# A change to a kernel

A Trainium2 kernel in raw Bass. Each change is traced through the code before it is run; then its result is given, and at the end why.

## The inputs

From the reference program:

~~~python
kernel_name = 'mk_xattn_ffn_d2_seqx_r4_a936d3'
~~~

The reference program's inputs, by name, type and shape:

~~~text
x: float32 [8, 256, 512]
ctx_2048: float32 [8, 256, 512]
mask_Bx1x2048_fk1: float32 [8, 1, 512]
mask_BxSx4224_bf0: bool [8, 256, 1056]
L0_xattn_Wq: float32 [256, 256]
L0_xattn_bq: float32 [256]
L0_xattn_Wk: float32 [256, 256]
L0_xattn_bk: float32 [256]
L0_xattn_Wv: float32 [256, 256]
L0_xattn_bv: float32 [256]
L0_ffn_weight1: bfloat16 [1408, 512]
L0_ffn_weight2: bfloat16 [1408, 512]
L0_ffn_weight3: bfloat16 [512, 1408]
L1_xattn_wq: float32 [512, 512]
L1_xattn_wk: float32 [512, 512]
L1_xattn_wv: float32 [512, 512]
L1_xattn_wo: float32 [512, 512]
L1_ffn_w1: float32 [1408, 512]
L1_ffn_w2: float32 [1408, 512]
L1_ffn_w3: float32 [512, 1408]
~~~

## The kernel

This version passes the check below. Parts that the changes do not touch are left out, as marked.

~~~python
from contextlib import ExitStack
import concourse.bass as bass
from concourse import mybir
F32 = mybir.dt.float32
BF16 = mybir.dt.bfloat16
FP16 = mybir.dt.float16
ALU = mybir.AluOpType
ACT = mybir.ActivationFunctionType
AX = mybir.AxisListType
P = 128
B = 8
S = 256
D = 512
F = 1408
DK = D // P
SK = S // P
FK = F // P
# ... lines 18 to 34 left out
BLOCKS = F * D // QB
BPP = BLOCKS // P
SP_P = 88
ROUND = 1.5 * 2.0 ** 23
XS = 1024.0
HS = 64.0
def wait(eng, sem, value):
    if isinstance(value, int) and value <= 0:
        return
    eng.wait_ge(sem, value)
# ... lines 45 to 50 left out
class Chain:
    def __init__(self, eng, sem, base=0):
        self.eng, self.sem, self.base, self.n = eng, sem, base, 0
    def __call__(self, instruction):
        instruction.then_inc(self.sem, 1)
        self.n += 1
        self.eng.wait_ge(self.sem, self.base + self.n)
def make_tools(nc, ctx):
    def sb(name, shape, dt):
        return ctx.enter_context(nc.sbuf_tensor(name, shape, dt))
    def ps(name, shape, dt=F32):
        return ctx.enter_context(nc.psum_tensor(name, shape, dt))
    def sem(name):
        return ctx.enter_context(nc.semaphore(name))
    return sb, ps, sem
def weights_block(nc, keep, dram, A):
    early = ExitStack()
    sb, ps, sem = make_tools(nc, early)
    keep["early"] = early
    keep["x_early"] = sb("x_early", [P, 3 * SK * D], F32)
# ... lines 71 to 76 stand in the diff
    sb, ps, sem = make_tools(nc, scope)
    WIDE = BPP * QB
    UNIT = WIDE // 4
    UB = BPP // 4
    UNITS = 12
    CHUNKS = ((0, 512), (512, 448), (960, 448))
# ... lines 83 to 98 left out
    pM = ps("pM", [P, D])
    pt = pV[:].bitcast(BF16)
# ... lines 101 to 113 left out
    rep = sb("block_scale", [P, 3, BPP], BF16)
# ... lines 115 to 117 left out
    top = sb("centred_peak", [SP_P, 6], F32)
    qf = sb("qf", [SP_P, 6], BF16)
# ... lines 120 to 149 left out
    PEAKS = [(0, 0, UB), (0, UB, BPP), (1, 0, BPP // 2), (1, BPP // 2, BPP), (2, 0, BPP // 2), (2, BPP // 2, BPP)]
# ... lines 151 to 302 left out
        step = Chain(dve, chain)
# ... lines 304 to 395 left out
    keep["weights"] = {
        "scope": scope, "sync": sync, "gpsimd": gpsimd, "scalar": scalar, "tensor": tensor, "vector": vector,
# ... lines 398 to 403 stand in the diff
    return x, xn
def head_attention_block(nc, keep, dram, A):
    W = keep["weights"]
    with ExitStack() as ctx:
        ctx.enter_context(W["scope"])
        sb, ps, sem = make_tools(nc, ctx)
# ... lines 410 to 416 left out
        halfpow = sb("halfpow", [P, SK], F32)
# ... lines 418 to 425 stand in the diff
        mv = sb("mv", [P, SK, 2], F32)
        rstd = sb("rstd", [P, SK], F32)
        mrow = sb("mrow", [P, D], F32)
# ... lines 429 to 437 stand in the diff
        vst = sb("vst", [P, DK, S], F32)
# ... lines 439 to 445 left out
        O = W["O"]
# ... lines 447 to 457 stand in the diff
        pV, pM = W["pV"], W["pM"]
        mk, mr = xres[0:B, 0, :], xres[0:B, 1, :]
        rowq = Qs[0:B].rearrange("p g h t -> p (g h) t")[:, 0:MASK_ROWS, :]
        rowk = Ks[0:B].rearrange("p g h t -> p (g h) t")[:, 0:MASK_ROWS + 3, :]
        names = ("w_in const_ln x_in  cx_in cx_read xr_in xr_read out_done out_store ln_stat ln_var ln_rstd ln_done "
# ... lines 463 to 469 stand in the diff
        filled = [sem(f"filled{i}") for i in range(NG)]
        maxrow = [sem(f"maxrow{i}") for i in range(NG)]
        x_t = A["x"].rearrange("b (k p) d -> b p k d", p=P)
# ... lines 473 to 477 left out
        MISC = {
            (0, 0): [("q", 0, 1), ("k", 0, 1)], (0, 1): [("nm", 1, 0), None], (0, 2): [("t", 3, -1), None],
            (0, 3): [("o", 0, -1), ("o", 1, -1)],
            (1, 0): [("q", 1, 1), ("k", 1, 1)], (1, 1): [("nm", 2, 0), None], (1, 2): [("t", 0, 0), None],
# ... lines 482 to 488 stand in the diff
            if kind == "mask":
# ... lines 490 to 498 left out
            if kind == "rep":
# ... lines 500 to 505 stand in the diff
        def row_units(b, g, c):
# ... lines 507 to 520 left out
        def _(sp):
# ... lines 522 to 548 left out
            def fill(b, g):
# ... lines 550 to 554 left out
                for m in (3, 2, 1):
# ... lines 556 to 559 left out
                    sp.dma_start(Qs[rows, g, :, :].rearrange("p h t -> p (h t)"),
                                 part.unsqueeze(0).broadcast_to([m, HD, G * D])).then_inc(filled[g], 16)
# ... lines 562 to 564 left out
                sp.dma_start(Qs[MASK_ROW:MAX_ROW, g, :, :],
# ... lines 566 to 571 stand in the diff
            sp.wait_ge(s["mask_done"], 1)
# ... lines 573 to 580 left out
# ... lines 581 to 595 stand in the diff
# ... lines 596 to 598 left out
                if not first:
                    sp.wait_ge(s["out_done"], 2 * b + 1)
                    sp.dma_start(x1_t[b - 1], xres[:]).then_inc(s["out_store"], 16)
                if not last:
                    store_parts(b + 1, 1)
# ... lines 604 to 617 stand in the diff
        def _(pe):
            held = []
            def run(kind, i, n):
                if kind == "x":
                    pe.wait_ge(s["max_done"], 64 * B)
                    pe.wait_ge(s["ln_done"], 2 * B + 2)
# ... lines 624 to 626 left out
                            x = nc.tensor.transpose(turned2[:, k // 2, c:c + P], xn2[:, t, P * k:P * (k + 1)], keep["identf"][:])
# ... lines 628 to 667 left out
                elif kind == "rep":
                    pe.wait_ge(s["rep_peaked"], 1)
                    for w in range(2):
                        x = nc.tensor.matmul(pM[0:1, P * w:P * w + SP_P], rep_top[:, w:w + 1],
                                             keep["identf"][0:SP_P, 0:SP_P], start=True, stop=True)
                    x.then_inc(s["rep_turned"], 1)
                elif kind == "one":
# ... lines 675 to 680 stand in the diff
                        x = nc.tensor.transpose(pM[:, P * tt:P * (tt + 1)], O[:, tt, P * i:P * (i + 1)],
                                                keep["identf"][:])
# ... lines 683 to 719 left out
            def body(b, first, last, ending):
                for g in range(NG):
                    for c in range(DK):
                        nb, ng, u0, next_one = row_units(b, g, c)
                        jobs = MISC.get((g, c), [None, None])
                        for half in range(2):
                            for j in (2 * half, 2 * half + 1):
                                column_scores(b, g, c, j)
                                if not (last and next_one):
                                    row_scores(nb, ng, u0 + j)
                            if half == 0:
                                if c:
                                    values(b, g, c - 1)
                                elif g:
                                    values(b, g - 1, DK - 1)
                                elif not first:
                                    values(b - 1, NG - 1, DK - 1)
                            if present(jobs[half], first, last):
                                kind, i, ahead = jobs[half]
                                run(kind, i, b + ahead)
                            if last and (g, c) in LAST and LAST[g, c][half]:
                                run(*LAST[g, c][half])
# ... lines 742 to 780 left out
            def body(b, first, last, ending):
                for g in range(NG):
                    for c in range(DK):
                        exps(b, g, c, 0)
                        if c == 0:
                            if g:
                                av_evac(b, g - 1)
                            elif not first:
                                av_evac(b - 1, NG - 1)
                            if g < 2 and not last:
                                q_evac(b + 1, g, (0,))
                        if c == 1:
                            if g < NG - 1:
                                nm_evac(b, g + 1)
                            elif not last:
                                nm_evac(b + 1, 0)
                        exps(b, g, c, 1)
                        if c == 0 and g < 2 and not last:
                            q_evac(b + 1, g, (1,))
                        if last and (g, c) == (3, 0):
                            act.wait_ge(s["x_turned"], 1)
                            nc.scalar.activation(xh.rearrange("p k t -> p (k t)"), turned2.rearrange("p a b -> p (a b)"),
                                                 ACT.Copy, scale=XS).then_inc(s["x_high"], 1)
# ... lines 804 to 884 left out
            def body(b, first, last, ending):
                for g in range(NG):
                    if not last and g < 2:
                        split(b + 1, g, (0,))
                    if g < NG - 1:
                        max_rows(b, g + 1)
                    elif not last:
                        max_rows(b + 1, 0)
                    if g < NG - 1:
                        value_group(b, g + 1)
                    elif not last:
                        value_group(b + 1, 0)
                    if not last and g < 2:
                        split(b + 1, g, (1,))
                    if g == 2 and not ending:
                        ln_pow(b + 2)
                    if g >= 2 and last:
                        ln_pow(B + g - 2)
            over_sequences(body)
        @block.vector
        def _(dve):
# ... lines 906 to 915 left out
            def dense_norm(h):
# ... lines 917 to 927 left out
                if h:
                    dve.wait_ge(s["x_turned"], 1)
                for k in range(SK):
                    nc.vector.tensor_scalar(xn2[:, k, :], x2[:, h, k, :], mv[:, k, 0:1], rstd[:, k:k + 1],
                                            ALU.subtract, ALU.mult).then_inc(s["ln_done"], 1)
            def dense_low():
                dve.wait_ge(s["x_high"], 1)
# ... lines 935 to 940 stand in the diff
                nc.vector.tensor_reduce(rep_top, rep_rows, AX.X, ALU.max,
                                        apply_absolute_value=True).then_inc(s["rep_peaked"], 1)
            def scale_power():
                step = Chain(dve, s["scale_chain"])
                dve.wait_ge(s["rep_turned"], 1)
                turned = pM[0:1, 0:2 * P].rearrange("p (w j) -> p w j", w=2)
                nc.vector.tensor_reduce(rep_two, turned[:, :, 0:SP_P], AX.X, ALU.max).then_inc(s["rep_read"], 1)
# ... lines 948 to 991 left out
            def v_evac(b, i):
                dve.wait_ge(s["v_pe"], 2 * b + i + 1)
                if i == 0:
                    wait(dve, s["vt_ready"], 4 * b)
                for k in range(2):
                    x = nc.vector.tensor_tensor(vst[:, 2 * i + k, :], pM[:, S * k:S * (k + 1)], bv[:], ALU.add)
                    x.then_inc(s["v_dve"] if k else s["dch"], 1)
# ... lines 999 to 1029 left out
                    nc.vector.tensor_scalar(bq4[:], bq[:], 0.25, None, ALU.mult).then_inc(s["bias"], 1)
# ... lines 1031 to 1042 left out
            def body(b, first, last, ending):
                for g in range(NG):
                    for c in range(DK):
                        nb, ng, u0, next_one = row_units(b, g, c)
                        for half in range(2):
# ... lines 1048 to 1056 left out
                            if g == 0 and c == 3 and not first:
                                residual(b - 1, (half,))
                            if last and half:
                                if (g, c) == (2, 0):
# ... lines 1061 to 1076 stand in the diff
                            context_peak(b + 1)
# ... lines 1078 to 1082 left out
def dense_block(nc, keep, dram, A, out):
    with ExitStack() as ctx:
        ctx.enter_context(keep["early"])
        sb, ps, sem = make_tools(nc, ctx)
        UNIT = FK * D // 4
# ... lines 1088 to 1098 left out
        hid0 = sb("hid0", [P, 2, FK, S], FP16)
# ... lines 1100 to 1104 left out
        thr = sb("threshold", [P, 3], F32)
# ... lines 1106 to 1111 stand in the diff
        v = [att[:, 4 + h].bitcast(FP16).rearrange("p (r k d) -> p r k d", r=2, d=D) for h in range(2)]
# ... lines 1113 to 1132 stand in the diff
        rinv = sb("rinv", [P, SK], F32)
        bank = [ps(f"double{i}", [P, 2, D]) for i in range(4)]
        const = sem("const2")
        x_in, stored = keep["x_in"], keep["out_store"]
        raw_in = {n: sem(f"raw_{n}_in") for n in WAT}
# ... lines 1138 to 1150 stand in the diff
        made = sem("made")
        act_did = sem("act_did")
        dve_did = sem("dve_did")
        ln_var = sem("ln_var2")
        ln_rstd = sem("ln_rstd2")
        ln_done = sem("ln_done2")
# ... lines 1157 to 1160 left out
        wf_summed = [sem(f"wf_summed{i}") for i in range(2)]
# ... lines 1162 to 1170 left out
        JOBS = (ups(0, 0) + [("turn", 0, 1, 0), ("down", 0, 0, 0)] + ups(0, 1)
                + [("turn", 1, 0, 0), ("down", 0, 1, 0), ("k", 1, 0, 0), ("q", 1, 0, 0), ("v", 1, 0, 0), ("turn", 1, 1, 0),
                   ("s", 1, 0, 0), ("k", 1, 1, 0), ("q", 1, 1, 0), ("pt", 1, 0, 0), ("v", 1, 1, 0), ("s", 1, 1, 0),
                   ("av", 1, 0, 0), ("pt", 1, 1, 0), ("wo", 1, 0, 0), ("av", 1, 1, 0),
                   ("turn", 2, 0, 0), ("wo", 1, 1, 0)]
                + ups(2, 0) + [("turn", 2, 1, 0), ("down", 2, 0, 0)] + ups(2, 1)
# ... lines 1177 to 1189 left out
        def made_at(it, n):
            return N * it + n + 1
# ... lines 1192 to 1195 left out
        def find(kind, l, h, i=0):
            return JOBS.index((kind, l, h, i))
# ... lines 1198 to 1206 left out
        flt = [A["f1w1t"].rearrange("(k p) f -> p k f", p=P), A["f1w2t"].rearrange("(k p) f -> p k f", p=P),
               A["f1w3t"].rearrange("(k p) f -> p k f", p=P)]
# ... lines 1209 to 1219 stand in the diff
        def runs(n):
# ... lines 1221 to 1223 left out
            lo, hi = UNIT * c, UNIT * (c + 1)
# ... lines 1225 to 1246 left out
        def _(sp):
            sp.wait_ge(stored, 16 * B + 16)
            for n in WAT:
                sp.dma_start(raw[n].rearrange("p (k e) -> p k e", e=D),
# ... lines 1251 to 1263 stand in the diff
            def ternary_chunks():
                for n in range(CHUNKS):
# ... lines 1266 to 1279 left out
            def body(it, last=False):
                load_context(it, 0)
                load_context(it, 1)
                if isinstance(it, int) and it == 0:
                    ternary_chunks()
                else:
                    load_context(it, 2)
                    load_context(it, 3)
                for h in range(2):
                    sp.wait_ge(dve_did, dve_at(it, find("down", 2, h)) - (last and h == 1))
                    sp.dma_start(o_dst[2 * it + h], x[:, h]).then_inc(x_out[h], 16)
                    sp.wait_ge(x_out[h], 16 * (it + 1))
                    if not last:
                        sp.dma_start(x[:, h], x_src[2 * it + 2 + h]).then_inc(x_in[h], 16)
# ... lines 1294 to 1298 left out
        def _(pe):
# ... lines 1300 to 1313 left out
                        y = nc.tensor.transpose(ps_[:, k // 2, c:c + P], xn[:, t, P * k:P * (k + 1)], keep["identf"][:])
                return y
            def product(it, job, ps_):
# ... lines 1317 to 1400 left out
                pe.wait_ge(act_did, act_at(it, find("av", 1, h)))
                for q, keep_ in ((0, (0, 1)), (1, (0,))):
                    if q:
                        pe.wait_ge(dve_did, dve_at(it, find("av", 1, h)))
                    for t in range(SK):
                        for k in range(DK):
                            for r in keep_:
# ... lines 1408 to 1434 stand in the diff
            body(B // 2 - 1, True)
        @block.scalar
        def _(act):
            def part(it, n, job, count):
                kind, l, h, i = job
                src = bank[n % 4]
                act.wait_ge(made, count)
# ... lines 1442 to 1444 left out
                elif kind == "up":
                    m = UPS[i][1]
                    wait(act, dve_did, dve_at(it, n) - 1)
                    y = nc.scalar.activation(th[:, 0:m, :], src[:, 0:m, 0:S], ACT.Tanh, scale=0.5 / XS)
                elif kind in ("q", "k", "v", "pt", "av"):
                    y = nc.scalar.activation(halves(kind, h, 0), flat, ACT.Copy, scale=by(kind))
                else:
# ... lines 1452 to 1464 stand in the diff
            def context_high(it, i):
                dst, c = context(i)
                act.wait_ge(stage_in[i % 2], 16 * (2 * it + i // 2 + 1))
                nc.scalar.activation(dst[:, 0].rearrange("p a b -> p (a b)"), stage[i % 2][:], ACT.Copy,
                                     scale=scale[:, c:c + 1]).then_inc(ctx_high, 1)
            def magnitudes(n):
                t, c = n // 4, n % 4
                act.wait_ge(wf_in[n % 2], chunk_loads(n, 0))
                nc.scalar.activation(f1[t][:, UNIT * c:UNIT * (c + 1)], wf[n % 2], ACT.Abs,
                                     accum_out=asum[:, t, c:c + 1]).then_inc(wf_summed[n % 2], 1)
            act.wait_ge(stored, 16 * B + 16)
            def body(it, last=False):
                for n, job in enumerate(JOBS):
                    if acts(job) and not (last and job == ("turn", 0, 0, 0)):
                        part(it, n, job, made_at(it, n))
                    if isinstance(it, int) and it == 0 and n in SUM_AFTER:
                        magnitudes(SUM_AFTER.index(n))
                    if isinstance(it, int) and it == 0 and n in SPLIT_AFTER:
                        weight_high(SPLIT_AFTER[n])
                    if isinstance(it, int) and it == 0 and n == 15:
                        act.wait_ge(w_low, 4)
                    if n in CONTEXT_AFTER:
                        context_high(it, CONTEXT_AFTER.index(n))
# ... lines 1488 to 1504 left out
        def _(dve):
            def norm(it, l, h, step):
                idx = ln_index(it, l, h)
                if l == 0:
                    dve.wait_ge(x_in[h], 16 * (it + 1))
                for k in range(SK):
                    x_ = nc.vector.bn_stats(st[:, k, :], x[:, h, k, :])
                step(x_)
                carry()
                for k in range(SK):
                    x_ = nc.vector.bn_aggr(mv[:, k, :], st[:, k, :])
                step(x_)
                nc.vector.tensor_scalar(mv[:, :, 1], mv[:, :, 1], LN_EPS, None, ALU.add).then_inc(ln_var, 1)
                dve.wait_ge(ln_rstd, idx + 1)
                order = [(0, 0), (0, 1), (1, 0), (1, 1), (2, 0), (2, 1)]
                p = order.index((l, h))
                if p:
                    wait(dve, made, turn_count("made", it, *order[p - 1]))
                else:
                    wait(dve, made, turn_count("made", it, 2, 1) - N if not isinstance(it, int) or it else 0)
                for k in range(SK):
                    nc.vector.tensor_scalar(xn[:, k, :], x[:, h, k, :], mv[:, k, 0:1], rstd[:, k:k + 1],
                                            ALU.subtract, ALU.mult).then_inc(ln_done, 1)
            def part(it, n, job, count, acount, step):
# ... lines 1529 to 1536 left out
                elif kind == "up":
# ... lines 1538 to 1550 left out
                    else:
                        step(nc.vector.scalar_tensor_tensor(ga[:, 0:m], th[:, 0:m], 1.0, b_, ALU.add, ALU.mult))
                        step(nc.vector.tensor_scalar(hid1[:, 0, f0:f0 + m, :], ga[:, 0:m], 0.5 * HS / XS, None, ALU.mult))
                        nc.vector.scalar_tensor_tensor(hid1[:, 1, f0:f0 + m, :], ga[:, 0:m], 0.5 * HS / XS,
                                                       hid1[:, 0, f0:f0 + m, :], ALU.mult,
                                                       ALU.subtract).then_inc(dve_did, 1)
                elif kind == "down":
                    dve.wait_ge(made, count)
                    s_ = hid_scale[:, 1:2] if l == 0 else 1.0 / HS
                    nc.vector.scalar_tensor_tensor(x[:, h].rearrange("p a b -> p (a b)"), flat, s_,
                                                   x[:, h].rearrange("p a b -> p (a b)"), ALU.mult,
                                                   ALU.add).then_inc(dve_did, 1)
# ... lines 1563 to 1569 stand in the diff
                                                   ALU.subtract).then_inc(dve_did, 1)
# ... lines 1571 to 1610 stand in the diff
                nc.vector.scalar_tensor_tensor(wat[n][:, 1].rearrange("p k e -> p (k e)"), raw[n], scale[:, i:i + 1],
                                               wat[n][:, 0].rearrange("p k e -> p (k e)"), ALU.mult,
                                               ALU.subtract).then_inc(w_low, 1)
            def context_low(it, i):
                dst, c = context(i)
                dve.wait_ge(ctx_high, 4 * it + i + 1)
# ... lines 1617 to 1626 stand in the diff
                step(nc.vector.tensor_scalar(nthr[:], thr[:], -1.0, None, ALU.mult))
            def ternary(n, step):
# ... lines 1629 to 1682 stand in the diff
        "rep": nc.dram_tensor("scr_rep", (3, BLOCKS), BF16, kind="Internal").ap(),
        "rowq": nc.dram_tensor("scr_rowq", (B, MASK_ROWS, D), BF16, kind="Internal").ap(),
        "rowk": nc.dram_tensor("scr_rowk", (B, MASK_ROWS + 3, D), BF16, kind="Internal").ap(),
        "q": nc.dram_tensor("scr_q", (B, 3, S, D), BF16, kind="Internal").ap(),
        "k": nc.dram_tensor("scr_k", (B, 3, S, D), BF16, kind="Internal").ap(),
        "x1": nc.dram_tensor("scr_x1", (B, S, D), F32, kind="Internal").ap(),
    }
    with ExitStack() as ctx:
        sb, ps, sem = make_tools(nc, ctx)
        keep = {
            "identf": sb("identf", [P, P], F32),
            "identb": sb("identb", [P, P], BF16),
            "f0": [sb("f0w1", [P, DK, F], BF16), sb("f0w2", [P, DK, F], BF16), sb("f0w3", [P, FK, D], BF16)],
            "f1": [sb("f1w1", [P, DK, F], BF16), sb("f1w2", [P, DK, F], BF16), sb("f1w3", [P, FK, D], BF16)],
        }
# ... lines 1698 to 1724 left out
    arrays, A = {}, {}
# ... lines 1726 to 1728 left out
        A[name] = nc.dram_tensor(f"in_{name}", a.shape, mybir.dt.from_np(a.dtype), kind="ExternalInput").ap()
# ... lines 1730 to 1733 left out
~~~

## The check

Each version is built for the chip and then run in the instruction-level simulator with its race detector on. The run must end, and the outputs must be finite and agree with the reference within bounds. A version can fail by a data race, a semaphore race, a deadlock, NaN or inf, wrong values, a read of memory that it has not written, or a refusal by the build. The simulator fills memory that was never written with NaN and refuses most reads of bytes that still belong to an earlier tile. The race detector takes semaphore waits and drains, with what follows from them, as order. Queue order serves between TensorE's matmuls and transposes, except in the row-tile case below; on another engine it does not order a compute instruction's write after an earlier compute instruction's read, whatever the distance. It also counts as data races, when nothing orders them, two engines on one PSUM bank and 32-partition quadrant, reads included; two matmuls from different row tiles of one tiling mode into one bank and quadrant; and two Pool instructions in which different Q7 cores both read or both write the same 16 partitions, the cores being counted from each operand's start partition. A wait on an engine's compute instruction covers its earlier compute instructions. Most reads of SBUF or PSUM bytes last written under another tensor's name are refused, padding included.

## Change 1, to the kernel above

~~~diff
--- before.py
+++ after.py
@@ -71,6 +71,7 @@
     keep["x_parts"] = sb("x_parts", [P, 2, DK, S], FP16)
     keep["hid_scale"] = sb("hid_scale", [P, 2], F32)
     keep["ctx_top"] = sb("ctx_top", [P, B], F32)
+    keep["att_scales"] = sb("att_scales", [P, 16], F32)
     keep["x_in"] = [sem(f"x_in2_{h}") for h in range(2)]
     keep["out_store"] = sem("out_store")
     scope = ExitStack()
@@ -398,6 +399,10 @@
         "prob": prob, "O": O, "U": U, "level": acc, "pV": pV, "pM": pM, "turns": len(turns), "turned_act": turned_act, "unit_dve": unit_dve, "units": UNITS,
         "d_used": d_used, "a_used": a_used, "d_steps": ND * UNITS, "a_steps": NA * UNITS, "const_b": const_b,
     }
+WAT = ("k", "v", "q", "o")
+def attention_scales_of(keep):
+    t = keep["att_scales"]
+    return t[:, 0:6], t[:, 6:12], t[:, 12:14], t[:, 14:15], t[:, 15:16]
 def early_tiles(keep):
     x = keep["x_early"][:, 0:2 * SK * D].rearrange("p (h k d) -> p h k d", h=2, d=D)
     xn = keep["x_early"][:, 2 * SK * D:3 * SK * D].rearrange("p (k d) -> p k d", d=D)
@@ -418,8 +423,8 @@
         pjunk = sb("pjunk", [P, 64], F32)
         vjunk = sb("vjunk", [P, 64], F32)
         start_junk = sb("start_junk", [P, 2], F32)
-        xin = sb("xin", [P, SK, D], F32)
-        cx = sb("cx", [P, SK, D], F32)
+        inputs = sb("inputs", [P, 2, SK, D], F32)
+        xin, cx = inputs[:, 0], inputs[:, 1]
         xres = sb("xres", [P, SK, D], F32)
         tgt = sb("tgt", [P, SK, D], F32)
         st = sb("st", [P, SK, 6], F32)
@@ -429,9 +434,11 @@
         mall = sb("mall", [B, D], F32)
         mcol = sb("mcol", [P, DK, B], F32)
         msrc = sb("msrc", [P, DK], F32)
-        qf = [sb(f"qf{i}", [P, D], F32) for i in range(2)]
-        qr = sb("qr", [P, D], F32)
-        qp = [sb(f"qp{i}", [P, 3, D], BF16) for i in range(2)]
+        splits = sb("splits", [P, 6 * D], F32)
+        qf = [splits[:, D * i:D * (i + 1)] for i in range(2)]
+        qr = splits[:, 2 * D:3 * D]
+        qp = [splits[:, 3 * D + 3 * D // 2 * i:3 * D + 3 * D // 2 * (i + 1)].bitcast(BF16).rearrange("p (r t) -> p r t", r=3)
+              for i in range(2)]
         Qs = sb("Qs", [STACK, NG, G, D], BF16)
         Ks = sb("Ks", [STACK, NG, G, D], BF16)
         prob = W["prob"]
@@ -447,11 +454,19 @@
         x2, xn2 = early_tiles(keep)
         xh, xl = keep["x_parts"][:, 0], keep["x_parts"][:, 1]
         hid_scale, ctx_top = keep["hid_scale"], keep["ctx_top"]
-        rep_rows = xin[0:SP_P, 0, 0:P].bitcast(BF16).rearrange("p (w j) -> p w j", w=2)
-        one_row = xin[0:1, 0, P:2 * P]
-        rep_top = xin[0:SP_P, 1, 0:2]
-        rep_two = xin[0:1, 1, 2:4]
-        hid_one = xin[0:1, 1, 4:5]
+        rep_rows = tgt[0:SP_P, 0, 0:P].bitcast(BF16).rearrange("p (w j) -> p w j", w=2)
+        one_row = tgt[0:1, 0, P:2 * P]
+        ones5 = tgt[0:5, 0, 2 * P:3 * P]
+        rep_top = tgt[0:SP_P, 1, 0:2]
+        rep_two = tgt[0:1, 1, 2:4]
+        hid_one = tgt[0:1, 1, 4:5]
+        tops = tgt[:, 1, 8:13]
+        top5 = tgt[0:5, 1, 16:17]
+        diag5 = tgt[0:5, 1, 24:29]
+        bound = tgt[:, 1, 32:37]
+        inv = tgt[:, 1, 40:46]
+        scale, unscale, kv_scale, s_scale, o_scale = attention_scales_of(keep)
+        raw = [inputs[:].rearrange("p a k d -> p (a k d)"), splits[:, 0:4 * D]]
         turned2 = W["level"][0][:, 0:2, :]
         level = [W["level"][i][:, c, :] for i in range(2) for c in range(3)]
         pA, pB = level[0:3], level[3:6]
@@ -463,7 +478,8 @@
                  "mrow_in mrow_read mall_in mcol_pe mcol_set msrc_set q_pe q_act q_mul q_pool q_store v_pe v_dve vt_ready a_pe max_done "
                  "nm_a nmp_done nm_pe nm_act b_pe exp_done av_pe av_act t_pe t_a t_done o_pe bias dch plch vt_zero vcopy "
                  "mask_in mask_chain mask_done mask_out rep_in rep_peaked rep_turned rep_read rep_peaked_one scale_chain scale_one scale_all scale_done "
-                 "x_turned x_high x_low cx_topped")
+                 "x_turned x_high x_low cx_topped topped top_pe top_read top_diag top_spread bound_read att_chain ones_set")
+        raw_in = [sem(f"raw_in{i}") for i in range(2)]
         s = {n: sem(n) for n in names.split() if n != "out_store"}
         s["out_store"] = keep["out_store"]
         q_out = [sem(f"q_out{i}") for i in range(2)]
@@ -482,7 +498,8 @@
             (2, 1): [("nm", 3, 0), None], (2, 2): [("t", 1, 0), None], (2, 3): [("v", 0, 1), ("v", 1, 1)],
             (3, 1): [("nm", 0, 1), None], (3, 2): [("t", 2, 0), None],
         }
-        LAST = {(2, 1): [None, ("rep", 0, 0)], (2, 3): [None, ("one", 0, 0)], (3, 0): [("x", 0, 0), None]}
+        LAST = {(2, 1): [None, ("rep", 0, 0)], (2, 3): [None, ("one", 0, 0)], (3, 0): [("x", 0, 0), None],
+                (3, 1): [("top", 0, 0), None], (3, 3): [("spread", 0, 0), None]}
         FIRST = {3: ("mask", 0, 0), 5: ("q", 0, 0), 6: ("k", 0, 0), 7: ("q", 1, 0), 8: ("k", 1, 0), 9: ("v", 0, 0),
                  10: ("v", 1, 0)}
         def emptied(kind, i, n):
@@ -500,6 +517,10 @@
                 return s["rep_read"], 1
             if kind == "one":
                 return s["scale_done"], 1
+            if kind == "top":
+                return s["top_read"], 1
+            if kind == "spread":
+                return s["bound_read"], 1
             return s["out_done"], 2 * n + i + 2
         def present(job, first, last):
             return job is not None and not (job[2] < 0 and first) and not (job[2] > 0 and last)
@@ -566,6 +587,15 @@
                              rq.unsqueeze(1).broadcast_to([MASK_ROWS, G, D])).then_inc(filled[g], 16)
                 sp.dma_start(Ks[MASK_ROW:STACK, g, :, :],
                              rk.unsqueeze(1).broadcast_to([MASK_ROWS + 3, G, D])).then_inc(filled[g], 16)
+            def load_attention_weights():
+                sp.wait_ge(s["v_pe"], 2 * B)
+                sp.wait_ge(s["cx_topped"], B)
+                sp.wait_ge(q_out[0], 32 * B)
+                sp.wait_ge(q_out[1], 32 * B)
+                for i, n in enumerate(WAT):
+                    wait(sp, s["topped"], i - 1)
+                    sp.dma_start(raw[i % 2].rearrange("p (k e) -> p k e", e=D),
+                                 A[f"a1w{n}t"].rearrange("(k p) e -> p k e", p=P)).then_inc(raw_in[i % 2], 16)
             load_mrow(0)
             load_ctx(0)
             next(weights)
@@ -581,15 +611,13 @@
             load_ctx(1)
             load_mrow(1)
             def body(b, first, last, ending):
-                if not first:
-                    wait(sp, s["out_store"], 16 * b)
-                    sp.dma_start(xres[:], x_t[b - 1]).then_inc(s["xr_in"], 16)
                 if b == 4:
+                    sp.wait_ge(s["out_store"], 16 * 3)
                     sp.wait_ge(W["turned_act"], W["turns"])
                     for h in range(2):
                         sp.dma_start(x2[:, h], x1_t[h]).then_inc(keep["x_in"][h], 16)
                 if last:
-                    sp.wait_ge(s["ln_done"], 2 * B)
+                    sp.wait_ge(s["q_pe"], 4 * B)
                     sp.dma_start(rep_rows, dram["rep"][0:2].rearrange("w (p j) -> p w j", p=SP_P)).then_inc(s["rep_in"], 16)
                 if not ending:
                     load_x(b + 2)
@@ -604,14 +632,16 @@
                     fill(b + 1, 1)
                 if not last:
                     fill(b + 1, 2)
+                sp.wait_ge(s["out_store"], 16 * (b + 1))
+                sp.dma_start(xres[:], x_t[b]).then_inc(s["xr_in"], 16)
+                if last:
+                    load_attention_weights()
                 if not ending:
                     load_mrow(b + 2)
                     load_ctx(b + 2)
                 if not last:
                     fill(b + 1, 3)
             over_sequences(body)
-            sp.wait_ge(s["out_store"], 16 * B)
-            sp.dma_start(xres[:], x_t[B - 1]).then_inc(s["xr_in"], 16)
             sp.wait_ge(s["out_done"], 2 * B + 1)
             sp.dma_start(x1_t[B - 1], xres[:]).then_inc(s["out_store"], 16)
         @block.tensor
@@ -675,6 +705,13 @@
                     pe.wait_ge(s["rep_peaked_one"], 1)
                     pe.wait_ge(s["scale_one"], 1)
                     nc.tensor.matmul(pM[:, 0:1], one_row, hid_one, start=True, stop=True).then_inc(s["scale_all"], 1)
+                elif kind == "top":
+                    pe.wait_ge(s["topped"], 5)
+                    nc.tensor.matmul(pM[0:5, 0:P], tops, keep["identf"][:], start=True, stop=True).then_inc(s["top_pe"], 1)
+                elif kind == "spread":
+                    pe.wait_ge(s["ones_set"], 1)
+                    pe.wait_ge(s["top_diag"], 1)
+                    nc.tensor.matmul(pM[:, 0:5], ones5, diag5, start=True, stop=True).then_inc(s["top_spread"], 1)
                 else:
                     pe.wait_ge(s["t_done"], 4 * n + 4)
                     for tt in range(DK):
@@ -935,6 +972,36 @@
                 nc.vector.scalar_tensor_tensor(xl.rearrange("p k t -> p (k t)"), turned2.rearrange("p a b -> p (a b)"), XS,
                                                xh.rearrange("p k t -> p (k t)"), ALU.mult,
                                                ALU.subtract).then_inc(s["x_low"], 1)
+            def weight_top(i):
+                dve.wait_ge(raw_in[i % 2], 16 * (i // 2 + 1))
+                nc.vector.tensor_reduce(tops[:, i:i + 1], raw[i % 2], AX.X, ALU.max,
+                                        apply_absolute_value=True).then_inc(s["topped"], 1)
+            def context_top():
+                nc.vector.tensor_reduce(tops[:, 4:5], ctx_top[:], AX.X, ALU.max).then_inc(s["topped"], 1)
+            def top_of_all():
+                nc.vector.memset(ones5, 1.0).then_inc(s["ones_set"], 1)
+                dve.wait_ge(s["top_pe"], 1)
+                nc.vector.tensor_reduce(top5, pM[0:5, 0:P], AX.X, ALU.max).then_inc(s["top_read"], 1)
+                dve.wait_ge(s["top_read"], 1)
+                nc.vector.tensor_scalar(diag5, keep["identf"][0:5, 0:5], top5, None, ALU.mult).then_inc(s["top_diag"], 1)
+            def attention_scales():
+                step = Chain(dve, s["att_chain"])
+                dve.wait_ge(s["top_spread"], 1)
+                nc.vector.tensor_scalar(bound, pM[:, 0:5], 1.0e-15, None, ALU.max).then_inc(s["bound_read"], 1)
+                dve.wait_ge(s["bound_read"], 1)
+                step(nc.vector.reciprocal(inv[:, 0:4], bound[:, 0:4]))
+                step(nc.vector.scalar_tensor_tensor(inv[:, 4:6], bound[:, 0:2], float(D),
+                                                    bound[:, 4:5].broadcast_to([P, 2]), ALU.mult, ALU.max))
+                step(nc.vector.reciprocal(inv[:, 4:6], inv[:, 4:6]))
+                bits = inv.bitcast(mybir.dt.int32)
+                step(nc.vector.tensor_scalar(bits, bits, 0x7F800000, None, ALU.bitwise_and))
+                step(nc.vector.tensor_scalar(scale, inv, 2.0 ** 15, None, ALU.mult))
+                step(nc.vector.reciprocal(unscale, scale))
+                step(nc.vector.scalar_tensor_tensor(kv_scale, scale[:, 4:6], 1.0 / XS, unscale[:, 0:2], ALU.mult, ALU.mult))
+                step(nc.vector.scalar_tensor_tensor(s_scale, unscale[:, 2:3], float(D) ** 0.5, unscale[:, 4:5],
+                                                    ALU.mult, ALU.mult))
+                step(nc.vector.scalar_tensor_tensor(o_scale, unscale[:, 5:6], float(D), unscale[:, 3:4],
+                                                    ALU.mult, ALU.mult))
             def scale_peaks():
                 nc.vector.memset(one_row, 1.0).then_inc(s["rep_peaked_one"], 1)
                 dve.wait_ge(s["rep_in"], 16)
@@ -1061,16 +1128,23 @@
                                     scale_peaks()
                                 elif (g, c) == (2, 1):
                                     scale_power()
+                                    weight_top(0)
                                 elif (g, c) == (2, 2):
                                     dense_norm(0)
+                                    weight_top(1)
+                                elif (g, c) == (2, 3):
+                                    weight_top(2)
                                 elif (g, c) == (3, 0):
                                     scale_set()
+                                    context_top()
+                                    weight_top(3)
                                 elif (g, c) == (3, 1):
                                     dense_low()
+                                    top_of_all()
                                 elif (g, c) == (3, 2):
                                     dense_norm(1)
-                            if g == 2 and c == 3 and not last:
-                                v_evac(b + 1, half)
+                                elif (g, c) == (3, 3):
+                                    attention_scales()
                         if g == 1 and c == 3 and not ending:
                             ln_stats(b + 2)
                         if g == 2 and c == 1 and not last:
@@ -1106,6 +1180,7 @@
         nthr = sb("neg_threshold", [P, 3], F32)
         hid1 = sb("hid1", [P, 2, FK, S], FP16)
         wf = [hid1[:, i].rearrange("p f t -> p (f t)").bitcast(F32) for i in range(2)]
+        wf_again = [hid0[:, i].rearrange("p f t -> p (f t)").bitcast(F32) for i in range(2)]
         att = sb("att", [P, 8, DK * S], F32)
         parts = [att[:, i].bitcast(FP16).rearrange("p (r k n) -> p r k n", r=2, n=S) for i in range(4)]
         qt, kt, pT, oT = parts
@@ -1113,20 +1188,9 @@
         pr = [att[:, 6 + h].rearrange("p (k d) -> p k d", d=D) for h in range(2)]
         cn = [sb(f"cn{h}", [P, 2, SK, D], FP16) for h in range(2)]
         ct = [sb(f"ct{h}", [P, 2, DK, S], FP16) for h in range(2)]
-        WAT = ("k", "v", "q", "o")
         raw = {n: att[:, 2 * i:2 * i + 2].rearrange("p a n -> p (a n)") for i, n in enumerate(WAT)}
         stage = [sb(f"context{i}", [P, DK * S], F32) for i in range(2)]
-        tops = sb("tops", [P, 5], F32)
-        top5 = sb("top5", [5, 1], F32)
-        diag5 = sb("diag5", [5, 5], F32)
-        ones5 = sb("ones5", [5, P], F32)
-        bound = sb("bound", [P, 5], F32)
-        inv = sb("bound_inv", [P, 6], F32)
-        scale = sb("att_scale", [P, 6], F32)
-        unscale = sb("att_unscale", [P, 6], F32)
-        kv_scale = sb("kv_scale", [P, 2], F32)
-        s_scale = sb("s_scale", [P, 1], F32)
-        o_scale = sb("o_scale", [P, 1], F32)
+        scale, unscale, kv_scale, s_scale, o_scale = attention_scales_of(keep)
         mx = sb("mx", [P, SK], F32)
         bias = sb("bias", [P, SK], F32)
         rsum = [sb(f"rsum{h}", [P, SK], F32) for h in range(2)]
@@ -1138,13 +1202,6 @@
         stage_in = [sem(f"context{i}_in") for i in range(2)]
         ctx_high = sem("ctx_high")
         ctx_low = sem("ctx_low")
-        topped = sem("topped")
-        top_turned = sem("top_turned")
-        top_diag = sem("top_diag")
-        top_spread = sem("top_spread")
-        top_read = sem("top_read")
-        att_chain = sem("att_chain")
-        att_set = sem("att_set")
         w_high = sem("w_high")
         w_low = sem("w_low")
         x_out = [sem(f"x_out{h}") for h in range(2)]
@@ -1209,11 +1266,9 @@
         f1 = [keep["f1"][t][:].rearrange("p k f -> p (k f)") for t in range(3)]
         CHUNKS = 12
         SUM_AFTER = [3, 4, 5, 6, 8, 9, 10, 11, 12, 13, 14, 16]
-        MAKE_BEFORE = {("s", 1, 0, 0): (0, 2), ("k", 1, 1, 0): (2, 3), ("q", 1, 1, 0): (3, 4), ("pt", 1, 0, 0): (4, 5),
-                       ("v", 1, 1, 0): (5, 6), ("s", 1, 1, 0): (6, 7), ("av", 1, 0, 0): (7, 9), ("av", 1, 1, 0): (9, 11),
-                       ("turn", 2, 0, 0): (11, 12)}
-        TOP_AFTER = {0: "k", 1: "v", 2: "q", 3: "o"}
-        SPLIT_AFTER = {9: "k", 10: "q", 11: "v", 12: "o"}
+        MAKE_BEFORE = [("s", 1, 0, 0), ("k", 1, 1, 0), ("q", 1, 1, 0), ("v", 1, 1, 0), ("s", 1, 1, 0), ("av", 1, 0, 0),
+                       ("wo", 1, 0, 0), ("wo", 1, 1, 0), ("up", 2, 0, 0), ("up", 2, 0, 1), ("up", 2, 0, 2), ("up", 2, 0, 3)]
+        SPLIT_AFTER = {8: "k", 9: "q", 10: "v", 11: "o"}
         CONTEXT_AFTER = [14, 15, 18, 20]
         def context(i):
             return (ct, cn)[i // 2][i % 2], 4 + i // 2
@@ -1251,13 +1306,13 @@
                              A[f"a1w{n}t"].rearrange("(k p) e -> p k e", p=P)).then_inc(raw_in[n], 16)
             def load_chunk(n, again):
                 if again and n < 2:
-                    sp.wait_ge(wf_summed[n], CHUNKS // 2)
+                    sp.wait_ge(made, made_at(0, find("down", 0, 1)))
                 elif again:
                     sp.wait_ge(tern, n - 1)
                 elif n >= 2:
                     sp.wait_ge(wf_summed[n % 2], n // 2)
                 for lo, hi, src in runs(n):
-                    dst = wf[n % 2][:, lo:hi]
+                    dst = (wf_again if again else wf)[n % 2][:, lo:hi]
                     if len(src.shape) == 3:
                         dst = dst.rearrange("p (k d) -> p k d", d=D)
                     sp.dma_start(dst, src).then_inc(wf_in[n % 2], 16)
@@ -1408,27 +1463,17 @@
                                 y = nc.tensor.matmul(ps_[:, t, :], oT[:, q, k, P * t:P * (t + 1)], wat["o"][:, r, k, :],
                                                      start=(q == 0 and k == 0 and r == 0), stop=(q == 1 and k == DK - 1))
                 return y
-            spare = bank[5 % 4][:, 1, :]
             def body(it, last=False):
                 for n, job in enumerate(JOBS):
                     if last and job == ("turn", 0, 0, 0):
                         continue
                     free(it, n)
-                    if isinstance(it, int) and it == 0 and n == 9:
-                        pe.wait_ge(top_read, 1)
                     if job[0] == "turn":
                         idx = ln_index(it, job[1], job[2]) + (6 if job[1:3] == (0, 0) else 0)
                         y = turn(it, job[1], job[2], bank[n % 4], 2 * idx + 2)
                     else:
                         y = product(it, job, bank[n % 4])
                     y.then_inc(made, 1)
-                    if isinstance(it, int) and it == 0 and n == 6:
-                        pe.wait_ge(topped, 5)
-                        nc.tensor.matmul(spare[0:5, 0:P], tops[:], keep["identf"][:], start=True,
-                                         stop=True).then_inc(top_turned, 1)
-                    if isinstance(it, int) and it == 0 and n == 7:
-                        pe.wait_ge(top_diag, 1)
-                        nc.tensor.matmul(spare[:, P:P + 5], ones5[:], diag5[:], start=True, stop=True).then_inc(top_spread, 1)
             body(0)
             with pe.Fori(1, B // 2 - 1) as it:
                 body(it)
@@ -1452,13 +1497,12 @@
                     act.wait_ge(dve_did, dve_at(it, n))
                     for t in range(SK):
                         y = nc.scalar.activation(pr[h][:, t, :], src[:, t, :], ACT.Exp, bias=bias[:, t:t + 1],
-                                                 scale=s_scale[:], accum_out=rsum[h][:, t:t + 1])
+                                                 scale=s_scale, accum_out=rsum[h][:, t:t + 1])
                         if t < SK - 1:
                             y.then_inc(chain_a, 1)
                 y.then_inc(act_did, 1)
             def weight_high(n):
                 act.wait_ge(raw_in[n], 16)
-                act.wait_ge(att_set, 1)
                 i = WAT.index(n)
                 nc.scalar.activation(wat[n][:, 0].rearrange("p k e -> p (k e)"), raw[n], ACT.Copy,
                                      scale=scale[:, i:i + 1]).then_inc(w_high, 1)
@@ -1563,7 +1607,7 @@
                 elif kind == "s":
                     dve.wait_ge(made, count)
                     step(nc.vector.tensor_reduce(mx[:], src[:], AX.X, ALU.max, negate=True))
-                    nc.vector.tensor_scalar(bias[:], mx[:], s_scale[:], None, ALU.mult).then_inc(dve_did, 1)
+                    nc.vector.tensor_scalar(bias[:], mx[:], s_scale, None, ALU.mult).then_inc(dve_did, 1)
                 elif kind in ("q", "k", "v", "pt", "av"):
                     dve.wait_ge(act_did, acount)
                     nc.vector.scalar_tensor_tensor(halves(kind, h, 1), flat, by(kind), halves(kind, h, 0), ALU.mult,
@@ -1571,40 +1615,12 @@
                 else:
                     dve.wait_ge(made, count)
                     step(nc.vector.reciprocal(rinv[:], rsum[h][:]))
-                    step(nc.vector.tensor_scalar(rinv[:], rinv[:], o_scale[:], None, ALU.mult))
+                    step(nc.vector.tensor_scalar(rinv[:], rinv[:], o_scale, None, ALU.mult))
                     for t in range(SK):
                         y = nc.vector.scalar_tensor_tensor(x[:, h, t, :], src[:, t, :], rinv[:, t:t + 1], x[:, h, t, :],
                                                            ALU.mult, ALU.add)
                     y.then_inc(dve_did, 1)
                     dve.wait_ge(dve_did, dve_at(it, n))
-            def weight_top(n):
-                dve.wait_ge(raw_in[n], 16)
-                i = WAT.index(n)
-                nc.vector.tensor_reduce(tops[:, i:i + 1], raw[n], AX.X, ALU.max, apply_absolute_value=True).then_inc(topped, 1)
-            def context_top():
-                nc.vector.tensor_reduce(tops[:, 4:5], keep["ctx_top"][:], AX.X, ALU.max).then_inc(topped, 1)
-            def top_of_all(step):
-                dve.wait_ge(top_turned, 1)
-                step(nc.vector.tensor_reduce(top5[:], bank[5 % 4][0:5, 1, 0:P], AX.X, ALU.max))
-                nc.vector.tensor_scalar(diag5[:], keep["identf"][0:5, 0:5], top5[:], None, ALU.mult).then_inc(top_diag, 1)
-            def attention_scales(step):
-                dve.wait_ge(top_spread, 1)
-                nc.vector.tensor_scalar(bound[:], bank[5 % 4][:, 1, P:P + 5], 1.0e-15, None, ALU.max).then_inc(top_read, 1)
-                dve.wait_ge(top_read, 1)
-                step(nc.vector.reciprocal(inv[:, 0:4], bound[:, 0:4]))
-                step(nc.vector.scalar_tensor_tensor(inv[:, 4:6], bound[:, 0:2], float(D),
-                                                    bound[:, 4:5].broadcast_to([P, 2]), ALU.mult, ALU.max))
-                step(nc.vector.reciprocal(inv[:, 4:6], inv[:, 4:6]))
-                bits = inv[:].bitcast(mybir.dt.int32)
-                step(nc.vector.tensor_scalar(bits, bits, 0x7F800000, None, ALU.bitwise_and))
-                step(nc.vector.tensor_scalar(scale[:], inv[:], 2.0 ** 15, None, ALU.mult))
-                step(nc.vector.reciprocal(unscale[:], scale[:]))
-                step(nc.vector.scalar_tensor_tensor(kv_scale[:], scale[:, 4:6], 1.0 / XS, unscale[:, 0:2], ALU.mult, ALU.mult))
-                step(nc.vector.scalar_tensor_tensor(s_scale[:], unscale[:, 2:3], float(D) ** 0.5, unscale[:, 4:5],
-                                                    ALU.mult, ALU.mult))
-                nc.vector.scalar_tensor_tensor(o_scale[:], unscale[:, 5:6], float(D), unscale[:, 3:4],
-                                               ALU.mult, ALU.mult).then_inc(att_set, 1)
-                dve.wait_ge(att_set, 1)
             def weight_low(n):
                 i = WAT.index(n)
                 dve.wait_ge(w_high, list(SPLIT_AFTER.values()).index(n) + 1)
@@ -1617,10 +1633,11 @@
                 nc.vector.scalar_tensor_tensor(dst[:, 1].rearrange("p a b -> p (a b)"), stage[i % 2][:], scale[:, c:c + 1],
                                                dst[:, 0].rearrange("p a b -> p (a b)"), ALU.mult,
                                                ALU.subtract).then_inc(ctx_low, 1)
-            def thresholds(step):
+            def magnitude_sums():
                 for i in range(2):
                     dve.wait_ge(wf_summed[i], CHUNKS // 2)
                 nc.vector.tensor_reduce(tsum[:], asum[:], AX.X, ALU.add).then_inc(rows_summed, 1)
+            def thresholds(step):
                 dve.wait_ge(sum_in, 16)
                 step(nc.vector.tensor_reduce(total[:], gsum[:].rearrange("q (p w) -> q w p", w=3), AX.X, ALU.add))
                 step(nc.vector.tensor_scalar(thr[:], total[:], 0.5 / (F * D), 0.5e-8, ALU.mult, ALU.add))
@@ -1629,54 +1646,48 @@
                 t, c = n // 4, n % 4
                 out = f1[t][:, UNIT * c:UNIT * (c + 1)]
                 dve.wait_ge(wf_in[n % 2], chunk_loads(n, 1))
-                step(nc.vector.tensor_scalar(out, wf[n % 2], nthr[:, t:t + 1], None, ALU.is_lt))
-                nc.vector.scalar_tensor_tensor(out, wf[n % 2], thr[:, t:t + 1], out, ALU.is_gt,
+                step(nc.vector.tensor_scalar(out, wf_again[n % 2], nthr[:, t:t + 1], None, ALU.is_lt))
+                nc.vector.scalar_tensor_tensor(out, wf_again[n % 2], thr[:, t:t + 1], out, ALU.is_gt,
                                                ALU.subtract).then_inc(tern, 1)
             dve.wait_ge(stored, 16 * B + 16)
             carry = Carrier(nc.vector, vjunk)
             start = Chain(dve, chain)
             start(nc.vector.memset(vjunk[:], 0.0))
-            start(nc.vector.memset(ones5[:], 1.0))
             lead = start.n
             def body(it, last=False, base=None):
                 step = Chain(dve, chain, base)
                 tstep = Chain(dve, chain_t)
-                astep = Chain(dve, att_chain)
                 for n, job in enumerate(JOBS):
                     if last and job == ("turn", 0, 0, 0):
                         continue
+                    if isinstance(it, int) and it == 0 and job == ("v", 1, 0, 0):
+                        magnitude_sums()
                     if isinstance(it, int) and it == 0 and job in MAKE_BEFORE:
-                        lo, hi = MAKE_BEFORE[job]
-                        if lo == 0:
+                        chunk = MAKE_BEFORE.index(job)
+                        if chunk == 0:
                             thresholds(tstep)
-                        for chunk in range(lo, hi):
-                            ternary(chunk, tstep)
+                        ternary(chunk, tstep)
                     skipped = last and n == N - 1
                     part(it, n, job, made_at(it, n) - skipped, act_at(it, n), step)
                     kind, l, h, _ = job
                     if kind in ("down", "wo") and l < 2:
                         dve.wait_ge(dve_did, dve_at(it, n))
                         norm(it, l + 1, h, step)
-                    elif kind == "down" and not last:
-                        norm(it + 1, 0, h, step)
+                    elif kind == "down" and not last and h == 0:
+                        norm(it + 1, 0, 0, step)
+                    if job == ("up", 0, 0, 2) and not (isinstance(it, int) and it == 0):
+                        norm(it, 0, 1, step)
                     if isinstance(it, int) and it == 0:
-                        if n in TOP_AFTER:
-                            weight_top(TOP_AFTER[n])
-                        if n == 3:
-                            context_top()
-                        if n == 6:
-                            top_of_all(astep)
-                        if n == 7:
-                            attention_scales(astep)
                         if n in SPLIT_AFTER:
                             weight_low(SPLIT_AFTER[n])
                     if n in CONTEXT_AFTER:
                         context_low(it, CONTEXT_AFTER.index(n))
                 return step.n
-            per = body(0, base=lead)
+            first = body(0, base=lead)
+            per = first + 2
             with dve.Fori(1, B // 2 - 1) as it:
-                body(it, base=lead + per * it)
-            body(B // 2 - 1, True, base=lead + per * (B // 2 - 1))
+                body(it, base=lead - 2 + per * it)
+            body(B // 2 - 1, True, base=lead - 2 + per * (B // 2 - 1))
 def build(nc, A, out, stop_after=3):
     dram = {
         "peak": nc.dram_tensor("scr_peak", (3, BLOCKS), F32, kind="Internal").ap(),
~~~

### Trace

1. The hunks, in order.
- `att_scales` [P,16] F32 is added under `early`. `WAT` and `attention_scales_of` become module level.
- `xin` and `cx` become halves of `inputs`. `qf`, `qr`, `qp` become slices of `splits` [P, 6*D].
- `rep_rows`, `one_row`, `rep_top`, `rep_two`, `hid_one` move from `xin` to `tgt`. New views of `tgt`: `ones5`, `tops`, `top5`, `diag5`, `bound`, `inv`. `raw` views lie over `inputs` and `splits`.
- New semaphores from `topped` to `ones_set`, and `raw_in[2]`. `LAST` gains ("top") at (3,1) and ("spread") at (3,3); `emptied` gains both.
- SP: `load_attention_weights`; the `xres` load moves later in `body`; `rep_rows` waits for `q_pe`.
- PE: "top" and "spread" matmuls in `pM`. DVE: `weight_top`, `context_top`, `top_of_all`, `attention_scales`; the dispatch under `if last and half` is extended, and the `v_evac(b + 1, half)` pair goes.
- Dense block: old tiles, semaphores, matmuls and scale code go; `wf_again` over `hid0`; `MAKE_BEFORE` becomes a list; `norm` of half 1 moves; chain bases shift by 2.

2. Slices of `splits`. With D = 512, `qf` takes 0..1024, `qr` 1024..1536, and `qp[0]` 1536..2304 F32, which is 1536 BF16, reshaped to 3 by 512. `qp[1]` ends at 3072 = 6*D. `raw[1]` is `splits[:, 0:2048]`, so it overlaps `qf`, `qr` and part of `qp[0]`, not `qp[1]`. The load waits `q_out[0]` and `q_out[1]` at 32*B, which covers the stores out of `qp`. `raw[0]` is 2*2*512 = 2048 columns, all of `inputs`. The views fit.

3. Does the moved `xres` load count correctly? The old start of body b waited `16 * b` after stores of x1[0..b-2], which is b-1 stores; so one earlier 16 is implied, as `sp.wait_ge(stored, 16 * B + 16)` confirms. The new place follows the store of x1[b-1] in body b: 16 + 16*b = 16*(b+1), the value awaited. For b=0 it is 16, for b=3 it is 64, for b=7 it is 128. At b == 4 the added `16 * 3` covers x1[0] and x1[1], the two tensors read. One `xr_in` increment per sequence remains. This adds up.

4. Are the new `tgt` views in order? `rep_rows` takes columns 0..128 of half 0, `one_row` 128..256, `ones5` 256..384. In half 1, `rep_top` is 0..2, `rep_two` 2..4, `hid_one` 4, `tops` 8..13, `top5` 16, `diag5` 24..29, `bound` 32..37, `inv` 40..46. They are disjoint. The last normal use of `tgt` is not printed; the SP waits `q_pe` at 4*B before overwriting.

5. The raw weight loads: i=0 and i=1 have no `topped` wait (values -1 and 0), i=2 waits 1, i=3 waits 2. `weight_top(0)` runs at (2,1), `weight_top(1)` at (2,2), `weight_top(2)` at (2,3) with `raw_in[0]` at 32, and `context_top`, then `weight_top(3)` at (3,0). The PE's "top" waits `topped` 5 and five increments exist. On the last trip these waits need `v_pe` at 2*B, which the PE gives at (2,3) of sequence 6 if it gets there.

6. "top" writes `pM[0:5, 0:P]`, at K=128, M=5, N=128, with fp32 operands; `top5` reads it after `top_pe`. "spread" is K=5, M=128, N=5, with `ones_set` and `top_diag` awaited. In `attention_scales` the chained steps each wait, and `bound` is read after `bound_read`. A scalar [P,1] operand is legal, and only one PSUM tensor input is used in each case.

7. The removed pair in the DVE `body`: `if g == 2 and c == 3 and not last:` / `v_evac(b + 1, half)`. Does something else call it for b+1? `MISC` still has `(2, 3): [("v", 0, 1), ("v", 1, 1)]`, so on every trip but the last the PE puts V of sequence b+1 into `pM`, half 0 with i=0, half 1 with i=1. `v_evac` is the DVE routine that waits `s["v_pe"]` at `2 * b + i + 1`, adds the bias from `pM` into `vst`, and increments `dch` and `v_dve`. No added line of the diff calls it. The hunk's old and new lines are all printed: after `elif (g, c) == (3, 3): attention_scales()` comes `if g == 1 and c == 3 and not ending:` directly. The left-out lines are untouched by the change. A call there for b+1 would have meant two evacuations of each half in the passing kernel, with `v_dve` doubled, so only the first sequence's call, matching `FIRST` jobs 9 and 10, is likely to stand there.

8. Following that through trip b = 0. At (2,3) half 0 the PE runs ("v", 0, 1) into `pM` and increments `v_pe`. The PSUM tile is free for another job only once its reader has finished; `emptied(kind, i, n)` returns that reader's semaphore and value, with the branch for "v" left out. The semaphore for a V job by `v_evac` is `v_dve`, of value 2*n + i + 1 = 3 for n=1, i=0. `v_dve` stands at 2 after sequence 0. With no `v_evac(1, 0)`, it stays at 2.

9. At half 1 the PE takes ("v", 1, 1), which also uses `pM`. If it waits for `emptied` of the previous job, it stops here for ever. Then `column_scores` and `row_scores` stop, ScalarE waits in `exps`, the DVE in its score reads, and the SP in `load_ctx(b + 2)`. Nothing can raise `v_dve`: only the DVE calls `v_evac`, and program order holds no such call.

10. If that `emptied` line were looser, would the kernel still end? `value_group(b + 1, 0)` on Pool consumes `vst` for the next sequence, and `v_evac`'s own wait `vt_ready` at 4*b shows the handover to it. A Pool wait on `v_dve` would starve likewise; without one the values would be those of sequence 0. The printed names make the wait far more likely.

11. Remaining places, briefly. `wf_again` lies over `hid0`; the reload waits `made_at(0, find("down", 0, 1))`, the last matmul reading `hid0` in layer 0. `magnitude_sums` precedes `thresholds`: ("v",1,0,0) comes before ("s",1,0,0) in `JOBS`. `MAKE_BEFORE` lists 12 chunks for `CHUNKS = 12`. Moving `norm` of half 1 out of the end of one trip into the next gives the first trip two fewer chained steps, matching `per = first + 2` and base `lead - 2`. Dense code is reached only after the attention loop in any case.

12. Weighing: the lost V evacuation is met in the first sequence on every schedule, before any of the last-trip additions or the dense block. The forecast is that the PE waits for a `v_dve` count no instruction raises and the engines stop behind it; wrong values come second, should the unseen waits be absent.

Verdict before the run: it deadlocks (chance of passing: 4 in 100).

### Result

The version deadlocked.

~~~text
DeadlockException: Deadlock detected!
simulate(): machine quiescent with 25 timeline(s) still parked — deadlock:
  The program has branches, so an instruction said to be still to come may never run.
  Core 0: PE is stuck at I-1912 (Matmult, kernel.py:682): v_dve (Sem159) is 2 and must be >= 3. Everything found on this core that adds to it has run; DVE I-8003 (TensorTensor, kernel.py:1064) is the last in program order.
  Core 0: DVE is stuck at I-8226 (TensorReduce, kernel.py:1045): a_pe (Sem161) is 76 and must be >= 77. PE I-1920 (Matmult, kernel.py:727) would add 1, but comes 6 instructions after I-
~~~

## Trying a fix

Step 7 found the fault: the removed `v_evac(b + 1, half)`. The first line of the message is step 8's: PE is stuck at 682 because `v_dve` is 2 and must be >= 3. The DVE's `a_pe` 76 against 77 is the stall behind it; that line is cut. Restoring the pair in its old place supplies both increments.

~~~diff
--- before.py
+++ after.py
@@ -1146,4 +1146,6 @@
                                 elif (g, c) == (3, 3):
                                     attention_scales()
+                            if g == 2 and c == 3 and not last:
+                                v_evac(b + 1, half)
                         if g == 1 and c == 3 and not ending:
                             ln_stats(b + 2)
~~~

Each V job of `MISC` at (2, 3) again has its reader in the same half, and `v_dve` rises by one per job as in the passing kernel. `not last` keeps it clear of the new last-trip calls. The risk is what the deadlock hid: the repeated chunk loads no longer wait for `wf_summed`, and the unprinted waits on `tern` and last readers of `tgt` must suit the new places. The printed counts agree, so a pass is likely. Chance of passing: 85 in 100.

The patched version passed the check.

The pass confirms that the restored pair cures the deadlock; the patched version was not run on a chip. It adds no more order than the old pair did and gives up nothing the change set out to do. Two readings are off. "The first line of the message" is the fourth, after the exception, the `simulate()` line and the note on branches. And the SP's wait on `tern` in `load_chunk` is printed. The try's worries about `wf_summed`, `tern` and `tgt` rest partly on left-out lines; no run tests those hunks alone.

## Why change 1 failed

A wait whose increments have all run and leave its semaphore short of the awaited value never ends. The rule comes from the code and the message. Before the change, the pair under `g == 2 and c == 3 and not last` kept producer and reader in step: each V job of `MISC` had one evacuation in the same half. A chip would hang too (not run); the Trainium skill's page "Debugging Trainium Hangs" lists unsatisfiable semaphore waits as a cause.

The trace in hindsight. The forecast was right. Steps 7 and 8 decided it. Both rested in part on left-out lines: the branch of `emptied` for V, and the guess that only sequence 0 is evacuated elsewhere. The message settles the count, and the pass shows that the removed pair was the missing call. Step 9's view of the DVE stuck in its score reads fits the message, but its words on ScalarE and the SP are not shown by it. Step 10's doubt about a looser wait is settled for PE; its Pool branch stays open. Step 4 stops too early: it counts the SP's wait on `q_pe` as the guard before `tgt` is overwritten, while `scale_peaks` on the DVE writes `one_row`, now also in `tgt`, before its wait on `rep_in` and with no printed wait on `q_pe`. The patched version passes with that line as it is, so the order is there by another way: likely the DVE's score waits on `a_pe` in the last trip, since PE runs the last Q and K jobs one trip earlier and a wait on its instruction covers its earlier ones.

To carry over. When a change removes a call, check it for its semaphore increments and for producers, here the `MISC` V jobs, that still run and wait for them.
